# A change to a kernel

A Trainium2 kernel in raw Bass. Each change is traced through the code before it is run; then its result is given, and at the end why.

## The inputs

The reference program's inputs, by name, type and shape:

~~~text
x: float32 [3125, 64]
src: int32 [103125]
dst: int32 [103125]
edge_attr_16: float32 [103125, 16]
edge_attr_64: float32 [103125, 64]
edge_attr_9: float32 [103125, 9]
L0_gnn_W_in: float32 [64, 128]
L0_gnn_b_in: float32 [128]
L0_gnn_eW1: float32 [4, 256, 64]
L0_gnn_eb1: float32 [4, 64]
L0_gnn_eW2: float32 [4, 64, 64]
L0_gnn_eb2: float32 [4, 64]
L0_gnn_nW1: float32 [4, 192, 128]
L0_gnn_nb1: float32 [4, 128]
L0_gnn_nW2: float32 [4, 128, 128]
L0_gnn_nb2: float32 [4, 128]
L0_gnn_W_out: float32 [128, 64]
L0_gnn_b_out: float32 [64]
L1_gnn_Wq: float32 [64, 128]
L1_gnn_Cqk: float32 [64, 9, 128]
L1_gnn_Cv: float32 [64, 9, 128]
L1_gnn_k_w1: float32 [64, 64]
L1_gnn_k_b1: float32 [64]
L1_gnn_k_w2: float32 [64, 128]
L1_gnn_k_b2: float32 [128]
L1_gnn_v_w1: float32 [64, 64]
L1_gnn_v_b1: float32 [64]
L1_gnn_v_w2: float32 [64, 128]
L1_gnn_v_b2: float32 [128]
L1_gnn_W_out: float32 [128, 64]
L1_gnn_W_self: float32 [64, 64]
L1_gnn_gamma: float32 [64]
L1_gnn_beta: float32 [64]
L2_gnn_W1: float32 [144, 64]
L2_gnn_b1: float32 [64]
L2_gnn_W2: float32 [64, 64]
L2_gnn_b2: float32 [64]
L2_gnn_W3: float32 [128, 64]
L2_gnn_b3: float32 [64]
~~~

## The kernel

This version passes the check below. Parts that the changes do not touch are left out, as marked.

~~~python
from contextlib import ExitStack
import concourse.bass as bass
from concourse import mybir
ALU = mybir.AluOpType
ACT = mybir.ActivationFunctionType
AX = mybir.AxisListType
F32 = mybir.dt.float32
BF16 = mybir.dt.bfloat16
I32 = mybir.dt.int32
P = 128
N = 3125
NE = 103125
NB = -(-N // P)
NPAD = NB * P
W = 8
# ... lines 16 to 39 left out
A, S = 16, 9
# ... lines 41 to 61 left out
        self.sem = ctx.enter_context(nc.semaphore("s_" + name))
        self.n = 0
    def at(self, ins, by=1):
        self.n += by
        ins.then_inc(self.sem, by)
# ... lines 67 to 93 left out
def build(nc, x_in, src_in, dst_in, ea16, ea64, ea9, L0_W_in, L0_b_in, L0_eW1, L0_eb1, L0_eW2, L0_eb2, L0_nW1,
# ... lines 95 to 97 left out
    with ExitStack() as ctx:
        signals = {}
        def sig(name):
            if name not in signals:
                signals[name] = Signal(nc, ctx, name)
            return signals[name]
# ... lines 104 to 107 left out
        PS = ctx.enter_context(nc.psum_tensor("psum", [P, 8 * 512], F32))
        bank = [PS[:, b * 512:(b + 1) * 512] for b in range(8)]
# ... lines 110 to 117 left out
        def step(ins):
            done.at(ins)
            dve.wait_ge(done.sem, done.n)
# ... lines 121 to 128 left out
        node_iota = sb("node_iota", [P, P])
        ones = sb("ones", [P, P])
        before = sb("before", [P, P])
# ... lines 132 to 141 left out
        def constants_pool():
            iota_done.at(pool.iota(node_iota[:], [[1, P]], base=0, channel_multiplier=0, allow_small_or_imprecise_dtypes=True))
            iota_done.at(pool.iota(lane[:], [[0, 1]], base=0, channel_multiplier=1, allow_small_or_imprecise_dtypes=True))
        def constants_dve():
# ... lines 146 to 148 left out
            step(dve.tensor_scalar(ident[:], node_iota[:], lane[:, 0:1], None, ALU.is_equal))
            patterns.at(dve.tensor_scalar(table[:, :, F_OTHER], table[:, :, F_OTHER], lane[:, 0:1], float(NB), ALU.add, ALU.mult))
            dve.tensor_scalar(before[:], node_iota[:], lane[:, 0:1], None, ALU.is_gt)
# ... lines 152 to 308 left out
        def count_dve(mine):
            step(dve.tensor_scalar(ibuf[:], mine[:], 7, None, ALU.logical_shift_right))
            step(dve.tensor_copy(bucket[:], ibuf[:]))
            for b in range(NB):
                step(dve.tensor_scalar(member[:], bucket[:], node_iota[:, b:b + 1], 0.0, ALU.is_equal, ALU.add, accum_out=cnt[:, b:b + 1]))
# ... lines 314 to 338 left out
        def ranks_s_dve():
            for b in range(NB):
                r = ranked[b % 2]
                step(dve.tensor_scalar(member[:], bucket[:], node_iota[:, b:b + 1], None, ALU.is_equal))
# ... lines 343 to 378 left out
        def pattern_d_sp():
            sp.wait_ge(patterns.sem, patterns.n)
            sp.nop(nofuse=True)
            filled_d.at(sp.dma_start(wide_rows[:, EC:TILES["d"], :], pattern[:].unsqueeze(1).broadcast_to([P, TILES["d"] - EC, WD])), 16)
        def ends_dve():
            step(dve.tensor_scalar(tile_ends[:], gend[0:1, :], -1.0, 0.0, ALU.add, ALU.max))
        def ends_sp(at):
# ... lines 386 to 388 left out
            for b in range(0, NB, CH):
# ... lines 390 to 392 left out
                for t_ in last:
                    filled_d.at(sp.dma_start(wide_rows[:, bass.ds(t_, 1), :], pattern[:].unsqueeze(1)), 16)
# ... lines 395 to 415 left out
        def digits_of(k, s_):
            i, j = k.i(s_), k.buf(s_)
            dve.tensor_tensor(oh_hi[j][:], iota_ps[:, 0:NB].unsqueeze(1).broadcast_to([P, W, NB]),
                              hi8[:, bass.ds(i * W, W)].unsqueeze(2).broadcast_to([P, W, NB]), ALU.is_equal)
            dve.tensor_tensor(oh_lo[j][:], iota_ps.unsqueeze(1).broadcast_to([P, W, P]),
                              lo8[:, bass.ds(i * W, W)].unsqueeze(2).broadcast_to([P, W, P]), ALU.is_equal).then_inc(digits.sem, 1)
        def columns_dve():
# ... lines 423 to 426 left out
            dve.tensor_copy(iota_ps, node_iota[:])
            dve.tensor_scalar(earlier, node_iota[:], lane[:, 0:1], None, ALU.is_lt)
# ... lines 429 to 498 left out
        def places_pe():
            pe.wait_ge(done.sem, done.n)
            def turn(k):
# ... lines 502 to 511 left out
                if k.live(1):
# ... lines 513 to 517 left out
                    pe.matmul(bank[4][:, 0:(W + 1) * NB], ident[:], snap[1 - j][:, W * NB:(W + 1) * NB].unsqueeze(1).broadcast_to([P, W + 1, NB]),
                              start=True, stop=True, skip_group_check=True)
                    for t in range(W):
                        ins = pe.matmul(bank[4][:, (t + 1) * NB:(W + 1) * NB], oh_lo[j][:, t, :],
                                        oh_hi[j][:, t, :].unsqueeze(1).broadcast_to([P, W - t, NB]), start=False, stop=True, skip_group_check=True)
                    ins.then_inc(prefixed.sem, 1)
            turns(pe, NT8, 2, 5, turn)
        def places_act():
            def turn(k):
                if k.live(1):
# ... lines 528 to 531 left out
                    act.copy(snap[j][:], bank[4][:, 0:(W + 1) * NB]).then_inc(snapped.sem, 1)
# ... lines 533 to 608 left out
        def transpose_nodes(src_t, dst_t):
# ... lines 610 to 618 left out
            def nodes_act():
                for i in range(NCH):
                    act.wait_ge(turned.sem, turned.n + i + 1)
                    act.copy(dst_t[:, i * CHN:(i + 1) * CHN], PS[0:D, i % 2 * 1024:i % 2 * 1024 + CHN]).then_inc(evicted.sem, 1)
# ... lines 623 to 627 left out
        def layernorm(t):
            mean = stat[:].unsqueeze(2).broadcast_to([P, NB, D])
            inv = stat2[:].unsqueeze(2).broadcast_to([P, NB, D])
# ... lines 631 to 674 left out
        def node_products(of, wide):
# ... lines 676 to 680 left out
            def products_dve():
                for i in range(NCH):
                    dve.wait_ge(product.sem, product.n + i + 1)
                    dve.tensor_tensor(
                        ptab[:, i * CH * D:(i + 1) * CH * D].rearrange("p (b f) -> p b f", f=D), out_of(i)[:, :, 0, :],
                        b1[:].unsqueeze(1).broadcast_to([P, CH, D]), ALU.add).then_inc(p_kept.sem, 1)
# ... lines 687 to 697 left out
            def products_act():
                for i in range(NCH):
# ... lines 700 to 702 left out
                    act.copy(rows_of[i % 2], out_of(i)[:, :, 1, :]).then_inc(evicted.sem, 1)
# ... lines 704 to 851 left out
        def factor_pe():
            pe.wait_ge(done.sem, biases_split)
            pe.wait_ge(weights_in.sem, weights_in.n)
            def turn(k):
                if k.t == keys_at:
                    keys_pe("s", table_kept)
                if k.live(5):
# ... lines 859 to 863 left out
                    for h in range(2):
                        pe.matmul(bank[lo + h][:, :], onesb[:], kvb2[:].unsqueeze(1).broadcast_to([3, 2, OKV]), start=True, stop=True)
# ... lines 866 to 885 left out
        def factor_act():
# ... lines 887 to 889 left out
            def turn(k):
# ... lines 891 to 903 left out
                if k.live(5):
# ... lines 905 to 909 left out
                    act.copy(eo[j][:, :, 0:OKV], PS[:, lo * 512:lo * 512 + EW * OKV].rearrange("p (t f) -> p t f", f=OKV)).then_inc(e_out.sem, 1)
                if k.live(4):
                    i, j = k.i(4), k.buf(4)
                    act.wait_ge(e_first.sem, e_first.n + i + 1)
                    if k.has(4, 2):
                        act.wait_ge(e_second.sem, e_second.n + i - 1)
                    act.activation(ehid[j][:], bank[1][:, 0:EW * P], ACT.Relu, bias=kvb1[:, 0:1]).then_inc(e_relu.sem, 1)
                if k.live(3):
                    i, j = k.i(3), k.buf(3)
                    act.wait_ge(e_turned.sem, e_turned.n + i + 1)
                    if k.has(3, 2):
                        act.wait_ge(e_first.sem, e_first.n + i - 1)
                    act.copy(einT[j][:], bank[0][0:D, 0:EW * P]).then_inc(e_turnT.sem, 1)
            turns(act, nf, 5, nf + 5, turn, AHEAD)
        keys_at, records_at = 40, 44
        scatter_s_pool()
        for g in range(4):
            features_sp(g)
            fields_dve(g)
        table_s_sp()
        for g in range(4, 8):
            features_sp(g)
        scatter_d_pool()
        for i in range(AHEAD):
            records_dve(i)
        table_s_dve()
        table_kept = done.n
        for i in range(AHEAD, records_at):
            records_dve(i)
        factor_pe()
        factor_act()
        keys_dve("s", keyt)
        keys_sp("s", keyt)
        for g in range(8, NG):
            features_sp(g)
        for i in range(records_at, nf):
            records_dve(i)
        for x in namesf:
            sig(x).n += nf
        for j in range(AHEAD):
            e_loaded[j].n += 16 * sum(loads[j::AHEAD])
        pre.close()
        kr = [sb(f"kr{j}", [P, W * P], BF16) for j in range(2)]
        oht = sb("oht", [P, W * P])
        oh = sb("oh", [P, W, P])
        z1T = sb("z1T", [HID, CHN])
        last_sh = sb("last_sh", [P, TILES["d"]])
        def net_buffers(of):
            stack = ctx.enter_context(ExitStack())
            def nb(name, shape, dt=F32):
                return stack.enter_context(nc.sbuf_tensor(f"{name}_{of}", shape, dt))
            return (stack, [nb(f"gi{j}", [P, W], I32) for j in range(AHEAD)], [nb(f"gx{j}", [P, W, D]) for j in range(AHEAD)],
                    [nb(f"msg{j}", [P, W * D]) for j in range(2)], nb("h1", [P, W * D]),
                    [nb(f"pre_s{j}", [P, W * D]) for j in range(2)], nb("aggT", [D, NPAD]), [oh, nb("oh_b", [P, W, P])])
        net, gi, gx, msg, h1, pre_s, aggT, ohs = net_buffers("l0")
        chunks = ctx.enter_context(ExitStack())
# ... lines 966 to 971 stand in the diff
            names = ("gi_set", "oht_set", "oh_set", "local_done", "pre_done", "pre_turned", "silu1", "second", "silu2", "summed", "added")
            gi_set, oht_set, oh_set, local_done, pre_done, pre_turned, silu1, second, silu2, summed, added = (sig(x) for x in names)
            keys_in = [sig(f"keys_in{j}") for j in range(2)]
            rows_in = [sig(f"rows_in{j}") for j in range(AHEAD)]
# ... lines 976 to 981 stand in the diff
                        i, j = k.i(0), k.buf(0)
                        if k.has(0, 2):
                            sp.wait_ge(oht_set.sem, oht_set.n + i - 1)
                            sp.nop(nofuse=True)
                        sp.dma_start(kr[j][:], keyrow[o][bass.ds(i * (W * P), W * P)].partition_broadcast(P)).then_inc(keys_in[j].sem, 16)
                        if k.fixed and k.t == 2 and "sp" in opening:
                            opening["sp"]()
                        if feature:
                            if k.has(0, 2):
                                sp.wait_ge(fe_turned.sem, fe_turned.n + i - 1)
                                sp.nop(nofuse=True)
                            sp.dma_start(fe[j][:], slot_rows[:, bass.ds(i * (W * FD), W * FD)]).then_inc(feat_in[j].sem, 16)
                turns(sp, n, depth, lead, turn, AHEAD)
            def messages_pool():
                def turn(k):
                    if k.live(0):
                        i, j = k.i(0), k.buf(0, AHEAD)
                        pool.wait_ge(gi_set.sem, gi_set.n + i + 1)
                        if k.has(0, AHEAD):
                            pool.wait_ge(pre_done.sem, pre_done.n + i - (AHEAD - 1))
                        pool.nop(nofuse=True)
                        for c_ in range(W):
                            if c_ % LEAD == 0 and (c_ or k.has(0, 1)):
                                pool.wait_ge(described.sem, described.n + i * W + (c_ - LEAD))
                                pool.nop(nofuse=True)
                            pool.indirect_dma_start(gx[j][:, c_, :], None, xr, bass.IndirectOffsetOnAxis(ap=gi[j][:, c_:c_ + 1], axis=0),
                                                    engine_sem=described.sem).then_inc(rows_in[j].sem, 16)
                turns(pool, n, depth, lead, turn, AHEAD)
            def messages_pe():
                def turn(k):
                    if k.live(4):
                        i, j = k.i(4), k.buf(4)
                        pe.wait_ge(pre_done.sem, pre_done.n + i + 1)
                        if k.has(4, 1):
                            pe.wait_ge(silu1.sem, silu1.n + i)
                        pe.nop(nofuse=True)
                        for q in range(GT):
                            ins = pe.transpose(bank[1][:, q * P:(q + 1) * P], pre_s[j][:, q * P:(q + 1) * P], ident[:])
                        ins.then_inc(pre_turned.sem, 1)
                    if feature and k.live(3):
                        i, j = k.i(3), k.buf(3)
                        pe.wait_ge(feat_in[j].sem, feat_in[j].n + k.uses(3) * 16)
                        if k.has(3, 1):
                            pe.wait_ge(fe_kept.sem, fe_kept.n + i)
                        pe.nop(nofuse=True)
                        for c_ in range(2):
                            ins = pe.transpose(bank[4][0:4 * FD, c_ * P:(c_ + 1) * P], fe[j][:, c_ * 4 * FD:(c_ + 1) * 4 * FD], ident[:])
                        ins.then_inc(fe_turned.sem, 1)
                    if k.live(3):
                        i, j = k.i(3), k.buf(3)
                        pe.wait_ge(oht_set.sem, oht_set.n + i + 1)
                        if feature:
                            pe.wait_ge(fe_kept.sem, fe_kept.n + i + 1)
                        if k.has(3, 1):
                            pe.wait_ge(pre_done.sem, pre_done.n + i)
                        pe.nop(nofuse=True)
                        local(i).then_inc(local_done.sem, 1)
                    if k.live(4):
# ... lines 1040 to 1043 left out
                        pe.nop(nofuse=True)
                        pe.matmul(bank[2][:, :], onesb[:], b2[:].unsqueeze(1).broadcast_to([3, W, D]), start=True, stop=True)
                        for q in range(GT):
                            ins = pe.matmul(bank[2][:, q * P:(q + 1) * P], h1[:, q * P:(q + 1) * P], w2[:], start=False, stop=True,
                                            skip_group_check=True)
                        ins.then_inc(second.sem, 1)
                    if k.live(5):
                        i, j = k.i(5), k.buf(5)
                        pe.wait_ge(silu2.sem, silu2.n + i + 1)
                        pe.wait_ge(oh_set.sem, oh_set.n + i + 1)
                        if k.has(5, 2):
                            pe.wait_ge(added.sem, added.n + i - 1)
                        pe.nop(nofuse=True)
                        for t in range(W):
                            ins = pe.matmul(sums(j, t // per), msg[j][:, t * D:(t + 1) * D], ohs[j][:, t, :],
                                            start=t % per == 0, stop=(t + 1) % per == 0)
                        ins.then_inc(summed.sem, 1)
                turns(pe, n, depth, lead, turn, AHEAD)
            def messages_act():
                def turn(k):
                    if k.fixed and k.t == 5 and "act" in opening:
                        opening["act"]()
                    if k.live(4):
                        i, j = k.i(4), k.buf(4)
                        act.wait_ge(pre_turned.sem, pre_turned.n + i + 1)
                        if k.has(4, 1):
                            act.wait_ge(second.sem, second.n + i)
                        act.activation(h1[:], bank[1][:, :], ACT.Silu).then_inc(silu1.sem, 1)
                    if feature and k.live(3):
                        i, j = k.i(3), k.buf(3)
                        act.wait_ge(fe_turned.sem, fe_turned.n + i + 1)
                        if k.has(3, 1):
                            act.wait_ge(local_done.sem, local_done.n + i)
                        act.copy(feT[:], bank[4][0:4 * FD, 0:2 * P]).then_inc(fe_kept.sem, 1)
                    if k.live(4):
                        i, j = k.i(4), k.buf(4)
                        act.wait_ge(second.sem, second.n + i + 1)
                        if k.has(4, 2):
                            act.wait_ge(summed.sem, summed.n + i - 1)
                        act.activation(msg[j][:], bank[2][:, :], ACT.Silu).then_inc(silu2.sem, 1)
                turns(act, n, depth, lead, turn, AHEAD)
            def messages_dve():
                def turn(k):
                    if k.live(0):
                        i, j = k.i(0), k.buf(0, AHEAD)
                        if k.has(0, AHEAD):
                            dve.wait_ge(rows_in[j].sem, rows_in[j].n + (k.uses(0, AHEAD) - 1) * (16 * W))
                        dve.tensor_copy(gi[j][:], gidx[o][:, bass.ds(i * W, W)]).then_inc(gi_set.sem, 1)
                    if k.live(3):
                        i, j = k.i(3), k.buf(3)
                        dve.wait_ge(keys_in[j].sem, keys_in[j].n + k.uses(3) * 16)
                        if k.has(3, 1):
                            dve.wait_ge(local_done.sem, local_done.n + i)
                        dve.tensor_scalar(oht[:], kr[j][:], lane[:, 0:1], None, ALU.is_equal).then_inc(oht_set.sem, 1)
                    if k.live(5):
                        i, j = k.i(5), k.buf(5)
# ... lines 1100 to 1106 stand in the diff
                        dve.wait_ge(summed.sem, summed.n + i + 1)
                        if k.has(6, 1):
                            dve.wait_ge(added.sem, added.n + i)
                        dve.nop(nofuse=True)
                        for h, b in enumerate(blocks_of(dve, o, i)):
                            a = aggT[:, bass.ds(b * P, P)]
                            ins = dve.tensor_tensor(a, a, sums(j, h), ALU.add)
                            if h < ng - 1:
                                ins.then_inc(part_added.sem, 1)
                                dve.wait_ge(part_added.sem, part_added.n + i * (ng - 1) + (h + 1))
                                dve.nop(nofuse=True)
                        ins.then_inc(added.sem, 1)
                    if k.live(3):
                        i, j, r = k.i(3), k.buf(3), k.buf(3, AHEAD)
                        dve.wait_ge(local_done.sem, local_done.n + i + 1)
                        dve.wait_ge(rows_in[r].sem, rows_in[r].n + k.uses(3, AHEAD) * (16 * W))
                        if k.has(3, 2):
                            dve.wait_ge(pre_turned.sem, pre_turned.n + i - 1)
                        dve.tensor_tensor(pre_s[j][:], bank[0][:, :], gx[r][:, :, :].rearrange("p t f -> p (t f)"), ALU.add).then_inc(pre_done.sem, 1)
                turns(dve, n, depth, lead, turn, AHEAD)
            part_added = sig("part_added")
            sum_banks = ((5, 6), (3, 7))
            def sums(j, h):
                return bank[sum_banks[j][h // 4]][0:D, h % 4 * P:(h % 4 + 1) * P]
# ... lines 1131 to 1136 stand in the diff
            messages_act()
            messages_dve()
            for x in names:
                sig(x).n += n
            part_added.n += n * (ng - 1)
            described.n += n * W
            if feature:
                fe_turned.n += n
                fe_kept.n += n
            for j in range(AHEAD):
                rows_in[j].n += 16 * W * len(range(j, n, AHEAD))
            for j in range(2):
                keys_in[j].n += 16 * len(range(j, n, 2))
                if feature:
                    feat_in[j].n += 16 * len(range(j, n, 2))
            if feature:
                join()
        def blocks_of(eng, o, i, tiles=W):
            ng = tiles // PER[o]
            return nc.values_load_multi_w_load_instructions(
                blk[o][0:1, bass.ds(i * ng, ng)], engines=[eng.engine], min_val=0, max_val=NB - 1,
                skip_runtime_bounds_check_because="each counts those of the NB - 1 inner block ends that lie at or before its group")[1]
        def gather_p(i):
            bl = blocks_of(pe, "s", i)
            for t in range(W):
                ins = pe.matmul(bank[0][:, t * D:(t + 1) * D], oht[:, t * P:(t + 1) * P],
                                ptab[:, bass.ds(bl[t // PER["s"]] * D, D)], start=True, stop=True)
            return ins
        qsts = [qst, qst_b]
        z1s = [z1T, hcur]
        kept_in = [sig(f"kept_in{j}") for j in range(2)]
        def layer(l):
            last = l + 1 == LAYERS
            def while_edges_sp():
                if l:
                    features_out_sp(l)
                    node_weights_sp(l)
                if not last:
                    product_weights_sp(l + 1)
            def while_edges_act():
                if not last:
                    chunk_in_act(l + 1)
            def sums_first():
                step(dve.memset(aggT[:], 0.0))
            def chunk_first():
                chunk_dve(l)
                chunk_pe(l)
                chunk_act(l)
                pe.wait_ge(chunk_kept.sem, chunk_kept.n)
                pe.nop(nofuse=True)
            edge_messages("s", gather_p, opening={"sp": while_edges_sp, "chunk": chunk_first if l else sums_first,
                                                  "act": while_edges_act})
            node_stage(l, last)
        def node_stage(l, last):
            added = sig("added")
            z_silu, z2_done, h_set, formed, p_kept, summed_up = (sig(x) for x in ("z_silu", "z2", "h_set", "formed", "p_kept", "x_added"))
# ... lines 1193 to 1240 left out
            def stage_act():
# ... lines 1242 to 1248 left out
                def evict(i):
# ... lines 1250 to 1252 left out
                    act.copy(qsts[i % 2][:], next_ps[:, :, 1, :]).then_inc(evicted.sem, 1)
# ... lines 1254 to 1262 left out
            def stage_dve():
# ... lines 1264 to 1271 left out
                def keep(i):
                    dve.wait_ge(formed.sem, formed.n + i + 1)
                    dve.tensor_tensor(ptab[:, i * CH * D:(i + 1) * CH * D].rearrange("p (b f) -> p b f", f=D), next_ps[:, :, 0, :],
                                      b1[:].unsqueeze(1).broadcast_to([P, CH, D]), ALU.add).then_inc(p_kept.sem, 1)
                def add(i):
# ... lines 1277 to 1280 left out
                    step(dve.tensor_tensor(s_, s_, b_out[:].unsqueeze(1).broadcast_to([P, CH, D]), ALU.add))
# ... lines 1282 to 1314 left out
        chunk_in, chunk_read, chunk_turned, chunk_kept = sig("chunk_in"), sig("chunk_read"), sig("chunk_turned"), sig("chunk_kept")
# ... lines 1316 to 1343 left out
        def chunk_pe(l):
            pe.wait_ge(chunk_in.sem, chunk_in.n)
            kept = chunk_kept.n
            for m, h, g0, ng in chunk_banks(l):
                if m >= 4:
                    pe.wait_ge(chunk_kept.sem, kept + m - 3)
# ... lines 1350 to 1354 left out
        def chunk_act(l):
            turned = chunk_turned.n - len(list(chunk_banks(l)))
            act.wait_ge(features_out.sem, features_out.n)
            for m, h, g0, ng in chunk_banks(l):
                act.wait_ge(chunk_turned.sem, turned + m + 1)
                chunk_kept.at(act.copy(turnedc[h][:, g0 * P:(g0 + ng) * P], bank[4 + m % 4][0:GT * FD, 0:ng * P]))
        def features_out_sp(l):
            sp.wait_ge(chunk_kept.sem, chunk_kept.n)
# ... lines 1363 to 1468 left out
        def q_act():
            for i in range(NCH):
                act.wait_ge(product.sem, product.n + i + 1)
                at = i % 2 * 1024
                act.copy(qtab[:, i * CHN:(i + 1) * CHN], PS[:, at:at + CHN]).then_inc(evicted.sem, 1)
# ... lines 1474 to 1592 left out
        def logits_act():
            def turn(k):
# ... lines 1595 to 1607 left out
                if k.live(4):
# ... lines 1609 to 1611 left out
                    act.copy(attall[:, bass.ds(i * (GT * H), GT * H)], att[j][:]).then_inc(s1["att_kept"].sem, 1)
                if k.live(1):
# ... lines 1614 to 1616 left out
                    for h in range(2):
                        for q in range(SQ):
                            ins = act.copy(xT2[j][q * DQ:(q + 1) * DQ, h, :], bank[0][h * DQ:(h + 1) * DQ, :])
# ... lines 1620 to 1732 left out
        def rows1_act():
            for q in range(MQ // 4):
                act.wait_ge(rows_turned1.sem, rows_turned1.n + q + 1)
                act.copy(lrow[:, q * 4 * P:(q + 1) * 4 * P], bank[q % 4][:, :]).then_inc(rows_kept1.sem, 1)
# ... lines 1737 to 1768 left out
            step(dve.tensor_copy(carry[:], bank[5][:, 0:1]))
        def back1_pe():
            pe.wait_ge(done.sem, done.n)
            pe.nop(nofuse=True)
            for q in range(MQ // 4):
                if q >= 4:
                    pe.wait_ge(less_set.sem, less_set.n + q - 3)
                    pe.nop(nofuse=True)
                for m in range(4):
                    ins = pe.transpose(bank[q % 4][:, m * P:(m + 1) * P], lrow[:, (q * 4 + m) * P:(q * 4 + m + 1) * P], ident[:])
                ins.then_inc(back_turned.sem, 1)
        def back1_dve():
            for q in range(MQ // 4):
                dve.wait_ge(back_turned.sem, back_turned.n + q + 1)
                for m in range(4):
                    a = by_tile[:, q * 4 + m, :, :]
                    ins = dve.tensor_tensor(a, a, bank[q % 4][:, m * P:(m + 1) * P].rearrange("p (h k) -> p h k", k=KQ), ALU.subtract)
                ins.then_inc(less_set.sem, 1)
        def exp_act():
            act.wait_ge(less_set.sem, less_set.n + MQ // 4)
            for c in range(4):
                part_ = attall[:, c * TILES["d"] * H // 4:(c + 1) * TILES["d"] * H // 4]
                act.activation(part_, part_, ACT.Exp).then_inc(ex_set.sem, 1)
        nodes_sp()
        rows1_dve()
        dve.wait_ge(loaded.sem, loaded.n)
        rows1_pe()
        rows1_act()
        split_bias(b2r[:], b2[:], b2w)
        cuts_dve()
        dve.wait_ge(rows_kept1.sem, rows_kept1.n + MQ // 4)
        forward()
        step(dve.tensor_copy(ends[:, 0:1], run[:, LQ - 1:LQ]))
        across(1)
        forward()
        step(dve.memset(carry[:], -BIG))
        backward()
        step(dve.tensor_copy(ends[:, 0:1], lrow[:, 0:1]))
        across(-1)
        backward()
        back1_pe()
        back1_dve()
        exp_act()
        for x in (rows_turned1, rows_kept1, back_turned, less_set):
            x.n += MQ // 4
        ex_set.n += 4
        join()
        loop3.close()
        acc, acc_odd = t1("acc", [P, NB * AW]), t1("acc_odd", [P, NB * AW])
        dve.memset(acc[:], 0.0)
        dve.memset(acc_odd[:], 0.0)
        loop2 = ExitStack()
        def t3(name, shape, dt=F32):
            return loop2.enter_context(nc.sbuf_tensor(name, shape, dt))
        v_in = [t3(f"v_in{j}", [P, W, H * HD]) for j in range(AHEAD)]
        msg1 = [t3(f"amsg{j}", [P, W, AW]) for j in range(2)]
# ... lines 1825 to 1830 stand in the diff
        s1 = {x: sig(x) for x in names2}
        acc_set = sig("part_added")
        v_here = [sig(f"v_here{j}") for j in range(AHEAD)]
        depth2, lead2 = 3, 8
        def psum_of(j, t):
            b = 1 + 3 * j + t // 3
            return PS[:, b * 512 + t % 3 * AW:b * 512 + (t % 3 + 1) * AW]
        def sums_sp():
            def turn(k):
                if k.live(0):
                    i, r = k.i(0), k.buf(0, AHEAD)
                    upto(sp, "msg_set", k, 0, AHEAD)
                    sp.nop(nofuse=True)
                    sp.dma_start(v_in[r][:].rearrange("p t f -> p (t f)"), vtab[:, bass.ds(i * (W * H * HD), W * H * HD)]).then_inc(v_here[r].sem, 16)
            turns(sp, G2, depth2, lead2, turn, AHEAD)
        def sums_pe():
            def turn(k):
                if k.live(2):
                    i, j = k.i(2), k.buf(2)
                    upto(pe, "oh1_set", k, 2)
                    upto(pe, "msg_set", k, 2)
                    upto(pe, "exs", k, 2)
                    if k.has(2, 2):
                        pe.wait_ge(acc_set.sem, acc_set.n + (i - 1) * W)
                    pe.nop(nofuse=True)
                    for t in range(W):
                        ins = pe.matmul(psum_of(j, t), ohs2[j][:, t, :], msg1[j][:, t, :], start=True, stop=True)
                    ins.then_inc(s1["summed1"].sem, 1)
            turns(pe, G2, depth2, lead2, turn, AHEAD)
        def sums_act():
            def turn(k):
                if k.live(1):
                    i, j = k.i(1), k.buf(1)
                    upto(act, "summed1", k, 1, 2)
                    act.nop(nofuse=True)
                    act.copy(msg1[j][:, :, 0:H * (HD + 1)].rearrange("p t (h d) -> p t h d", h=H)[:, :, :, HD],
                             attall[:, bass.ds(i * (W * H), W * H)].rearrange("p (t h) -> p t h", h=H)).then_inc(s1["exs"].sem, 1)
            turns(act, G2, depth2, lead2, turn, AHEAD)
        def sums_pool():
            def turn(k):
                if k.live(1):
                    i, j, r = k.i(1), k.buf(1), k.buf(1, AHEAD)
                    upto(pool, "summed1", k, 1, 2)
                    pool.wait_ge(v_here[r].sem, v_here[r].n + k.uses(1, AHEAD) * 16)
                    pool.tensor_tensor(
                        msg1[j][:, :, 0:H * (HD + 1)].rearrange("p t (h d) -> p t h d", h=H)[:, :, :, 0:HD],
                        v_in[r][:].rearrange("p t (h d) -> p t h d", h=H),
                        attall[:, bass.ds(i * (W * H), W * H)].rearrange("p (t h) -> p t h", h=H).unsqueeze(3).broadcast_to([P, W, H, HD]),
                        ALU.mult).then_inc(s1["msg_set"].sem, 1)
            turns(pool, G2, depth2, lead2, turn, AHEAD)
        def sums_dve():
            def turn(k):
                if k.live(1):
# ... lines 1884 to 1890 stand in the diff
                    upto(dve, "summed1", k, 3)
                    dve.nop(nofuse=True)
                    for t, b in enumerate(blocks_of(dve, "d", i)):
                        a = (acc, acc_odd)[t % 2][:, bass.ds(b * AW, AW)]
                        if t >= 2 or k.has(3, 1):
                            dve.wait_ge(acc_set.sem, acc_set.n + i * W + t - 1)
                            dve.nop(nofuse=True)
                        dve.tensor_tensor(a, a, psum_of(j, t), ALU.add).then_inc(acc_set.sem, 1)
            turns(dve, G2, depth2, lead2, turn, AHEAD)
        sums_sp()
        sums_pe()
        sums_act()
        sums_pool()
        sums_dve()
        for x in names2:
            s1[x].n += G2
        acc_set.n += G2 * W
        for j in range(AHEAD):
            v_here[j].n += 16 * len(range(j, G2, AHEAD))
        join()
        loop2.close()
        att_o = t1("att_o", [P, NB, D])
        den = t1("den", [P, CH * H])
        upd, updT = hcur, z1T
        av = acc[:].rearrange("p (b w) -> p b w", w=AW)
        upd_set = sig("upd_set")
        def update1_dve():
            step(dve.tensor_tensor(acc[:], acc[:], acc_odd[:], ALU.add))
            dve.tensor_copy(deg[:], av[:, :, AW - 1])
            for i in range(NCH):
                a4 = av[:, i * CH:(i + 1) * CH, 0:AW - 1].rearrange("p b (h d) -> p b h d", h=H)
                step(dve.tensor_scalar(den[:].rearrange("p (b h) -> p b h", h=H), a4[:, :, :, HD], 1e-16, None, ALU.add))
                step(dve.reciprocal(den[:], den[:]))
                if i:
                    dve.wait_ge(turned.sem, turned.n + i)
                for b in range(CH):
                    ins = dve.tensor_tensor(
                        upd[:, b * P:(b + 1) * P].rearrange("p (h d) -> p h d", h=H), a4[:, b, :, 0:HD],
                        den[:, b * H:(b + 1) * H].unsqueeze(2).broadcast_to([P, H, HD]), ALU.mult)
                ins.then_inc(upd_set.sem, 1)
                if i:
                    dve.wait_ge(product.sem, product.n + i)
                dve.tensor_copy(xcc[:], xT[:, i * CHN:(i + 1) * CHN]).then_inc(copied.sem, 1)
                dve.wait_ge(product.sem, product.n + i + 1)
                step(dve.tensor_copy(att_o[:, i * CH:(i + 1) * CH, :], bank[2][:, 0:CH * D].rearrange("p (b f) -> p b f", f=D)))
        def update1_pe():
            for i in range(NCH):
                pe.wait_ge(upd_set.sem, upd_set.n + i + 1)
                if i:
                    pe.wait_ge(evicted.sem, evicted.n + i)
                pe.nop(nofuse=True)
                for b in range(CH):
                    ins = pe.transpose(PS[:, b * P:(b + 1) * P], upd[:, b * P:(b + 1) * P], ident[:])
                ins.then_inc(turned.sem, 1)
                pe.wait_ge(evicted.sem, evicted.n + i + 1)
                pe.wait_ge(copied.sem, copied.n + i + 1)
# ... lines 1947 to 1952 left out
        def update1_act():
            for i in range(NCH):
# ... lines 1955 to 1957 left out
                act.copy(updT[:], PS[:, 0:CHN]).then_inc(evicted.sem, 1)
# ... lines 1959 to 1974 left out
        step(dve.tensor_tensor(att_o[:], att_o[:], mu[:].unsqueeze(1).broadcast_to(across), ALU.subtract))
# ... lines 1976 to 1987 left out
        step(dve.tensor_tensor(att_o[:], att_o[:], part[:].unsqueeze(1).broadcast_to(across), ALU.mult))
        step(dve.tensor_tensor(att_o[:], att_o[:], beta[:].unsqueeze(1).broadcast_to(across), ALU.add))
# ... lines 1990 to 1992 left out
        net, gi, gx, msg, h1, pre_s, aggT, ohs = net_buffers("l2")
# ... lines 1994 to 2007 left out
            sd_done.at(act.activation(dinv[:], dinv[:], ACT.Sqrt))
            dve.wait_ge(sd_done.sem, sd_done.n)
            step(dve.reciprocal(dinv[:], dinv[:]))
            step(dve.tensor_tensor(dinv[:], dinv[:], some[:], ALU.mult))
        def gather_p_features(i):
            bl = blocks_of(pe, "d", i)
            for c_ in range(2):
                for half in range(2):
                    at = (2 * c_ + half) * P
                    pe.matmul(bank[0][:, at:at + P], feT[:, c_ * P:(c_ + 1) * P], w1e[half],
                              start=at == 0, stop=True, skip_group_check=True)
            for t in range(W):
                ins = pe.matmul(bank[0][:, t * D:(t + 1) * D], oht[:, t * P:(t + 1) * P],
                                ptab[:, bass.ds(bl[t // PER["d"]] * D, D)], start=False, stop=True, skip_group_check=True)
            return ins
        edge_messages("d", gather_p_features, feature=True, opening={"chunk": degrees})
        biased, silu_done = sig("biased"), sig("silu_done")
        qs = [qst, qst_c]
        def update2_dve():
            def bias(i):
                dve.wait_ge(product.sem, product.n + i + 1)
                dve.tensor_tensor(qs[i % 2][:], bank[i % 2][:, 0:CH * D].rearrange("p (b f) -> p b f", f=D),
                                  b3[:].unsqueeze(1).broadcast_to([P, CH, D]), ALU.add).then_inc(biased.sem, 1)
            def add(i):
                dve.wait_ge(silu_done.sem, silu_done.n + i + 1)
                s_ = xn[:, i * CH:(i + 1) * CH, :]
                step(dve.tensor_tensor(s_, s_, qs[i % 2][:], ALU.add))
            bias(0)
            for i in range(1, NCH):
                bias(i)
                add(i - 1)
            add(NCH - 1)
        def update2_pe():
            for i in range(NCH):
                if i >= 2:
                    pe.wait_ge(biased.sem, biased.n + i - 1)
                for b in range(CH):
                    o, mine = bank[i % 2][:, b * D:(b + 1) * D], slice(i * CHN + b * P, i * CHN + (b + 1) * P)
                    pe.matmul(o, xT[:, mine], w3a, start=True, stop=False)
                    ins = pe.matmul(o, aggT[:, mine], w3b, start=False, stop=True)
                ins.then_inc(product.sem, 1)
        def update2_act():
            for i in range(NCH):
                act.wait_ge(biased.sem, biased.n + i + 1)
                act.activation(qs[i % 2][:], qs[i % 2][:], ACT.Silu).then_inc(silu_done.sem, 1)
        update2_dve()
        update2_pe()
        update2_act()
        for x in (product, biased, silu_done):
            x.n += NCH
        layernorm(xn)
        cv3 = conv[:].rearrange("p (b f) -> p b f", f=D)
        dinv_b = dinv[:].unsqueeze(2).broadcast_to([P, NB, D])
        step(dve.tensor_tensor(sq[:], xn[:], dinv_b, ALU.mult))
        sp.wait_ge(done.sem, done.n)
        sp.nop(nofuse=True)
# ... lines 2064 to 2069 stand in the diff
        gi_set, oh_set, summed, added = (sig(x) for x in names3)
        tile_added = sig("part_added")
        rows_in3 = [sig(f"rows_in{j}") for j in range(AHEAD)]
        def conv_pool():
            def turn(k):
                if k.live(0):
                    i, j = k.i(0), k.buf(0, AHEAD)
                    pool.wait_ge(gi_set.sem, gi_set.n + i + 1)
                    if k.has(0, AHEAD):
                        pool.wait_ge(summed.sem, summed.n + i - (AHEAD - 1))
                    pool.nop(nofuse=True)
                    for c_ in range(W):
                        if c_ % LEAD == 0 and (c_ or k.has(0, 1)):
                            pool.wait_ge(described.sem, described.n + i * W + (c_ - LEAD))
                            pool.nop(nofuse=True)
                        pool.indirect_dma_start(gx[j][:, c_, :], None, xr, bass.IndirectOffsetOnAxis(ap=gi[j][:, c_:c_ + 1], axis=0),
                                                engine_sem=described.sem).then_inc(rows_in3[j].sem, 16)
            turns(pool, n3, 4, 6, turn, AHEAD)
        def conv_pe():
            def turn(k):
                if k.live(3):
                    i, j, b = k.i(3), k.buf(3, AHEAD), k.buf(3)
                    pe.wait_ge(oh_set.sem, oh_set.n + i + 1)
                    pe.wait_ge(rows_in3[j].sem, rows_in3[j].n + k.uses(3, AHEAD) * (16 * W))
                    if k.has(3, 2):
                        pe.wait_ge(added.sem, added.n + i - 1)
                    pe.nop(nofuse=True)
                    for t in range(W):
                        ins = pe.matmul(bank[b][:, t * D:(t + 1) * D], ohs[b][:, t, :], gx[j][:, t, :], start=True, stop=True)
                    ins.then_inc(summed.sem, 1)
            turns(pe, n3, 4, 6, turn, AHEAD)
        def conv_dve():
            def turn(k):
                if k.live(0):
                    i, j = k.i(0), k.buf(0, AHEAD)
                    if k.has(0, AHEAD):
                        dve.wait_ge(rows_in3[j].sem, rows_in3[j].n + (k.uses(0, AHEAD) - 1) * (16 * W))
                    dve.tensor_copy(gi[j][:], gidx["d"][:, bass.ds(i * W, W)]).then_inc(gi_set.sem, 1)
                if k.live(3):
                    i, b = k.i(3), k.buf(3)
# ... lines 2110 to 2116 stand in the diff
                    dve.wait_ge(summed.sem, summed.n + i + 1)
                    if k.has(4, 1):
                        dve.wait_ge(added.sem, added.n + i)
                    dve.nop(nofuse=True)
                    for t, b in enumerate(blocks_of(dve, "d", i)):
                        a = conv[:, bass.ds(b * D, D)]
                        ins = dve.tensor_tensor(a, a, bank[j][:, t * D:(t + 1) * D], ALU.add)
                        if t < W - 1:
                            ins.then_inc(tile_added.sem, 1)
                            dve.wait_ge(tile_added.sem, tile_added.n + i * (W - 1) + (t + 1))
                            dve.nop(nofuse=True)
                    ins.then_inc(added.sem, 1)
            turns(dve, n3, 4, 6, turn, AHEAD)
        conv_pool()
        conv_pe()
        conv_dve()
        for x in names3:
            sig(x).n += n3
        tile_added.n += n3 * (W - 1)
        for j in range(AHEAD):
            rows_in3[j].n += 16 * W * len(range(j, n3, AHEAD))
        join()
        step(dve.tensor_tensor(cv3, cv3, dinv_b, ALU.mult))
        step(dve.tensor_tensor(xn[:], xn[:], cv3, ALU.add))
        layernorm(xn)
        result = sig("keys_out")
        result.at(sp.dma_start(out[0:(NB - 1) * P, :].rearrange("(b p) f -> p b f", p=P), xn[:, 0:NB - 1, :]), 16)
        result.at(sp.dma_start(out[(NB - 1) * P:N, :], xn[0:N - (NB - 1) * P, NB - 1, :]), 16)
        sp.wait_ge(result.sem, result.n)
        sp.nop(nofuse=True)
        join()
IN = ["x", "src", "dst", "edge_attr_16", "edge_attr_64", "edge_attr_9",
      "L0_gnn_W_in", "L0_gnn_b_in", "L0_gnn_eW1", "L0_gnn_eb1", "L0_gnn_eW2", "L0_gnn_eb2", "L0_gnn_nW1",
      "L0_gnn_nb1", "L0_gnn_nW2", "L0_gnn_nb2", "L0_gnn_W_out", "L0_gnn_b_out", "L1_gnn_Wq", "L1_gnn_Cqk",
      "L1_gnn_Cv", "L1_gnn_k_w1", "L1_gnn_k_b1", "L1_gnn_k_w2", "L1_gnn_k_b2", "L1_gnn_v_w1", "L1_gnn_v_b1",
      "L1_gnn_v_w2", "L1_gnn_v_b2", "L1_gnn_W_out", "L1_gnn_W_self", "L1_gnn_gamma", "L1_gnn_beta",
      "L2_gnn_W1", "L2_gnn_b1", "L2_gnn_W2", "L2_gnn_b2", "L2_gnn_W3", "L2_gnn_b3"]
def kernel(**inputs):
    import numpy as np
    import concourse.bacc as bacc
    from concourse.bass_utils import run_bass_kernel_spmd
    nc = bacc.Bacc("TRN2", target_bir_lowering=False, num_devices=1)
    arrays, args = {}, []
    for name in IN:
        a = np.ascontiguousarray(inputs[name])
        arrays["in_" + name] = a
        args.append(nc.dram_tensor("in_" + name, a.shape, mybir.dt.from_np(a.dtype), kind="ExternalInput").ap())
    args.append(nc.dram_tensor("out_0", (N, D), F32, kind="ExternalOutput").ap())
    build(nc, *args)
    r = run_bass_kernel_spmd(nc, [arrays], core_ids=[0])
    return r.results[0]["out_0"]
~~~

## The check

Each version is built for the chip and then run in the instruction-level simulator with its race detector on. The run must end, and the outputs must be finite and agree with the reference within bounds. A version can fail by a data race, a semaphore race, a deadlock, NaN or inf, wrong values, a read of memory that it has not written, or a refusal by the build. The simulator fills memory that was never written with NaN and refuses most reads of bytes that still belong to an earlier tile.

## Change 1, to the kernel above

~~~diff
--- before.py
+++ after.py
@@ -966,6 +966,7 @@
         chunk = [chunks.enter_context(nc.sbuf_tensor(f"chunk{j}", [P, CHUNK, FD], F32)) for j in range(2)]
         turnedc = [chunks.enter_context(nc.sbuf_tensor(f"turnedc{j}", [GT * FD, CHUNK // GT * P], F32)) for j in range(2)]
         qst_b = chunks.enter_context(nc.sbuf_tensor("qst_b", [P, CH, D], F32))
+        iota_kept = sig("iota_kept")
         def edge_messages(o, local, feature=None, opening={}):
             n, per = TILES[o] // W, PER[o]
             ng = W // per
@@ -976,6 +977,12 @@
             feat_in = [sig(f"feat_in{j}") for j in range(2)]
             fe_turned, fe_kept = sig("fe_turned"), sig("fe_kept")
             depth, lead = 6, 8
+            counting = node_iota[:] if feature else bank[4][:, 0:P]
+            def iota_act():
+                if chunk_kept.n:
+                    act.wait_ge(chunk_kept.sem, chunk_kept.n)
+                iota_kept.at(act.copy(counting, node_iota[:]))
+                dve.wait_ge(iota_kept.sem, iota_kept.n)
             def messages_sp():
                 def turn(k):
                     if k.live(0):
@@ -1100,7 +1107,7 @@
                         if k.has(5, 2):
                             dve.wait_ge(summed.sem, summed.n + i - 1)
                         dve.tensor_tensor(
-                            ohs[j][:], node_iota[:].unsqueeze(1).broadcast_to([P, W, P]),
+                            ohs[j][:], counting.unsqueeze(1).broadcast_to([P, W, P]),
                             key[o][:, bass.ds(i * W, W)].unsqueeze(2).broadcast_to([P, W, P]), ALU.is_equal).then_inc(oh_set.sem, 1)
                     if k.live(6):
                         i, j = k.i(6), k.buf(6)
@@ -1131,6 +1138,8 @@
             join()
             if "chunk" in opening:
                 opening["chunk"]()
+            if not feature:
+                iota_act()
             messages_sp()
             messages_pool()
             messages_pe()
@@ -1825,6 +1834,8 @@
         ohs2 = [oh, t3("oh_c", [P, W, P])]
         for j in range(2):
             dve.memset(msg1[j][:], 1.0)
+        iota1 = bank[0][:, 0:P]
+        step(dve.tensor_copy(iota1, node_iota[:]))
         join()
         G2 = TILES["d"] // W
         names2 = ["oh1_set", "msg_set", "exs", "summed1"]
@@ -1884,7 +1895,7 @@
                     i, j = k.i(1), k.buf(1)
                     upto(dve, "summed1", k, 1, 2)
                     dve.tensor_tensor(
-                        ohs2[j][:], node_iota[:].unsqueeze(1).broadcast_to([P, W, P]),
+                        ohs2[j][:], iota1.unsqueeze(1).broadcast_to([P, W, P]),
                         key["d"][:, bass.ds(i * W, W)].unsqueeze(2).broadcast_to([P, W, P]), ALU.is_equal).then_inc(s1["oh1_set"].sem, 1)
                 if k.live(3):
                     i, j = k.i(3), k.buf(3)
@@ -2064,6 +2075,8 @@
         loaded.at(sp.dma_start(xr.rearrange("(b p) f -> p b f", p=P), sq[:]), 16)
         sp.wait_ge(loaded.sem, loaded.n)
         sp.nop(nofuse=True)
+        iota3 = bank[2][:, 0:P]
+        step(dve.tensor_copy(iota3, node_iota[:]))
         join()
         n3 = TILES["d"] // W
         names3 = ("gi_set", "oh_set", "summed", "added")
@@ -2110,7 +2123,7 @@
                     if k.has(3, 2):
                         dve.wait_ge(summed.sem, summed.n + i - 1)
                     dve.tensor_tensor(
-                        ohs[b][:], node_iota[:].unsqueeze(1).broadcast_to([P, W, P]),
+                        ohs[b][:], iota3.unsqueeze(1).broadcast_to([P, W, P]),
                         key["d"][:, bass.ds(i * W, W)].unsqueeze(2).broadcast_to([P, W, P]), ALU.is_equal).then_inc(oh_set.sem, 1)
                 if k.live(4):
                     i, j = k.i(4), k.buf(4)
~~~

### Trace

1. The diff, hunk by hunk.
 - Hunk 1 creates the semaphore `iota_kept`.
 - Hunk 2 adds `counting` (`node_iota[:]` with features, else `bank[4][:, 0:P]`) and `iota_act`: an ACT wait on `chunk_kept`, an ACT copy, a DVE wait.
 - Hunk 3 makes the one-hot `ohs[j]` compare read `counting`.
 - Hunk 4 calls `iota_act()` after the `chunk` opening when there is no feature.
 - Hunk 5 adds `iota1 = bank[0][:, 0:P]`, filled by a DVE copy under `step` before `join()`. Hunk 6 reads it for `ohs2[j]`.
 - Hunk 7 adds `iota3 = bank[2][:, 0:P]`, filled the same way. Hunk 8 reads it for `ohs[b]`.

2. Operand legality. Each copy writes 128 fp32 values, 512 bytes, at the start of a 2 KiB bank, from SBUF `node_iota`. The Trainium skill's PSUM page lets ScalarE and VectorE write 4-byte dtypes there, so both copies are legal. Each changed `tensor_tensor` has the iota from PSUM and `key[...]`. If `key` sits in SBUF there is one PSUM tensor input, within the same page's limit. Over the trips `key[o][:, bass.ds(...)]` spans all slots of `o`, and `PS` is one tensor over all eight banks, so `key` cannot be a PSUM tensor of its own. The output is SBUF. The values 0 to 127 are exact in fp32, so `is_equal` sees the same numbers as before.

3. Names. `iota_act` reads `chunk_kept`, assigned in `build` after `node_stage` is defined. Is it bound before the first call? `layer(0)` uses `chunk_in_act`, among the helpers placed with those signals, and `chunk_first` already reads `chunk_kept` the same way. The call of `layer` is in left-out lines; its need for those helpers puts it later. `iota_act` is a local function defined before its call.

4. Which banks does `edge_messages("s")` use in its loop? `gather_p` writes bank 0. The transposes of `pre_s` write bank 1, and `second` writes bank 2. `sum_banks = ((5, 6), (3, 7))`: even trips use 5 and 6, odd trips 3 and 7. The only loop writes to bank 4 are the `fe` transposes under `if feature`. For `"s"` the default is `feature=None`, so those are absent and bank 4 is untouched on every trip. With `feature=True`, `counting` is `node_iota[:]` and `iota_act` is not called, so the `fe`/`feT` traffic meets no reader of an iota in bank 4.

5. Layer 0 start. `join()` stands unconditionally above the opening. `sums_first` only memsets `aggT`. If `chunk_kept.n` is 0 there are no counted chunk copies to wait for; if a chunk round was emitted earlier, the wait is to its full count. ACT copies, `iota_kept.at` raises the count to 1, and DVE waits for 1. The wait is queued before `messages_dve()`, so the first read, in trip 5 at `k.live(5)`, follows the completed write.

6. Layer 1 start. `chunk_first` issues `chunk_pe(l)`, which writes banks 4 to 7, bank 4 at m = 0, 4, 8. `chunk_act` waits `turned + m + 1`, reads `bank[4 + m % 4]` and increments `chunk_kept`. Could the iota copy overtake or collide with a transpose? ACT waits for the full `chunk_kept.n`. The last chunk copy waited for the last `chunk_turned`, which by the Trainium skill's tensor page follows all earlier matmuls, since these complete in program order. All PE writes and all ACT reads of bank 4 are therefore finished before the iota write. After that PE goes to the message loop, which never touches bank 4. That is closed by `act.wait_ge(chunk_kept.sem, chunk_kept.n)`.

7. Is there a cycle in these waits? DVE waits on `iota_kept`; ACT waits on its own chunk copies; these wait on PE; PE waits on `chunk_in` and `chunk_kept`. Any DVE part, `chunk_dve(l)`, is queued before the new DVE wait. `features_out` comes from SP work queued during the previous edges. Nothing in the chain needs a later DVE instruction. Only ACT increments `iota_kept`, one per `"s"` call, and DVE waits for each exact value before the next one, so no other increment can meet a wait.

8. The tail of `edge_messages("s")` has no `join()`, since that is under `if feature`. Can `node_stage` overwrite bank 4 while DVE still reads it? The last `ohs` compare, i = n-1, increments `oh_set` to its final count. PE at `k.live(5)` executes `pe.wait_ge(oh_set.sem, oh_set.n + i + 1)` before its last sums. Every PE instruction of `node_stage` is queued behind that wait, so any PE write to bank 4 is after the last read. The left-out lines hold the stage's ACT and DVE code; DVE's own follows its reads in a strict FIFO. The printed ACT copy of the stage only reads PSUM, from `next_ps`, to write `qsts`. A consumer of a PE product there is behind PE, thus behind the same wait. An ACT access to bank 4 that waits on nothing from PE cannot be excluded from the printed lines, but none is visible. The next layer refills bank 4 only after a new `join()`.

9. The attention sums. Before hunk 5 the banks 0 to 3 were used by `back1_pe` and read by `back1_dve`, which both precede the `join()` before `loop3.close()`. DVE then writes bank 0, `step` waits for it, and another `join()` follows. In the loop `b = 1 + 3 * j + t // 3`: j = 0 gives banks 1, 1, 1, 2, 2, 2, 3, 3 and j = 1 gives 4, 4, 4, 5, 5, 5, 6, 6. Bank 0 is never touched. `sums_act` and `sums_pool` work on SBUF only. A `join()` ends the loop before `update1_pe` transposes into `PS[:, b * P:...]`, bank 0 included. The last read is therefore safe.

10. The convolution. The feature call ends with `join()`, so its bank 2 use is over. `update2_pe` writes `bank[i % 2]`, banks 0 and 1 only, and DVE reads those. DVE then writes bank 2 and waits through `step`, before `join()`. `conv_pe` writes `bank[b]` with `b = k.buf(3)`, a two-way index: trip 0 bank 0, trip 1 bank 1, the last trip 0 or 1. Its width is W * D = 512 columns, exactly one bank, so no write spills from bank 1 into bank 2. The inner loop rebinding of `b` in `conv_dve` comes after the one-hot, and `iota3` is fixed beforehand.

11. Written bits. ACT and DVE writes leave `has_written` unchanged. Could a later accumulation add onto the iota? Matmuls into bank 0 after the sums begin with transposes in `update1_pe`, which do not accumulate, or with `start=True`, as in `gather_p_features`. Bank 2 is not written by PE again in the printed code. Bank 4 is next written by chunk transposes or `fe` transposes, which take no sum from old data.

12. Space and resources. SBUF does not grow; PSUM was already allocated whole. One semaphore is added, and the Trainium skill gives 256 per core. The total in use cannot be formed with so many names left out; the reuse of names such as `part_added` hints at thrift but shows no limit reached.

13. Weighing. No fault follows from the printed lines. The riskiest access is the ACT copy into bank 4 after the chunk transposes, closed by the full `chunk_kept` wait, with the read side at the tail closed by PE's wait on `oh_set`. Residual doubt lies in unseen `node_stage` lines and the semaphore total. The expected result is a pass.

Verdict before the run: it passes the check (chance of passing: 90 in 100).

### Result

The version passed the check. It also gave the right result on a Trainium2 chip.

## Why change 1 passed

A near version failed with a data race:

~~~text
RaceCondition: Single-core race (core 0)
WRITE(psum) without proper synchronization with prior op READ(psum) which is Activation instruction #1569, but this WRITE is only synchronized with Activation instructions through #1566.
Prior Instruction I-19913 : ACT TensorCopy wait:S[s_chunk_turned]>=17 out=[dt.float32@turnedc1_set+3584:[[4480, 112], [1, 512]]] in=[dt.float32@psum_set+2048:[[4096, 112], [1, 512]]]  update:S[s_chunk_kept]++1
Current Instruction I-19918 : ACT TensorCopy out=[dt.float32@psum_set+2048:[[4096, 128], [1, 128]]] in=[dt.float32@node_iota_set:[[128, 128], [1, 128]]]  update:S[s_iota_kept]++1
~~~

From that version to this one:

~~~diff
--- before.py
+++ after.py
@@ -980,4 +980,6 @@
             counting = node_iota[:] if feature else bank[4][:, 0:P]
             def iota_act():
+                if chunk_kept.n:
+                    act.wait_ge(chunk_kept.sem, chunk_kept.n)
                 iota_kept.at(act.copy(counting, node_iota[:]))
                 dve.wait_ge(iota_kept.sem, iota_kept.n)
~~~

The place most easily broken is the start of a later `"s"` call, where `opening["chunk"]` runs `chunk_act`. It reads `bank[4 + m % 4]`, and `iota_act` then writes `counting`, that is `bank[4][:, 0:P]`, on the same engine.

The near version had no wait there. Its message names the pair. I-19913, a chunk copy, reads PSUM at +2048, which is 4 * 512 and so bank 4. It waits for `s_chunk_turned` >= 17 and increments `s_chunk_kept`. I-19918, the iota copy, writes the same offset with no wait. The message counts ACT instructions as synchronized only through #1566, while the read is #1569.

The rule comes from the message: being queued later on ACT does not order a write after an earlier ACT read of the same bytes. The added `act.wait_ge(chunk_kept.sem, chunk_kept.n)` waits for every chunk copy counted so far, that read included. `if chunk_kept.n:` skips it where no chunk copy has been counted.

At the reading end, PE waits on `oh_set` up to the last one-hot before its last sums, so later PE writes follow the compares. Banks 0 and 2 are filled under `step` before a `join()`, and their loops use other banks.

The trace in hindsight. The forecast was right, and step 6 decided it with the full `chunk_kept` wait.

Step 6 is false in "bank 4 at m = 0, 4, 8": the message shows a bank 4 read waiting for `s_chunk_turned` >= 17, likely m = 16, so the list stops short. The wait covers it all the same.

Step 11 is false in "Bank 4 is next written by chunk transposes or `fe` transposes": after each `"s"` call `node_stage` writes bank 4 first, in left-out lines, with `start=True`, so nothing is added onto the iota; `sums_pe` also writes bank 4 for j = 1, as step 9 itself lists.

Step 8 is too weak in "DVE's own follows its reads in a strict FIFO": the message reports just such a pair on ACT, a read and a later write on one queue, as a race, so queue order alone would not clear a DVE write to bank 4.

Steps 2, 3, 7, 8 and 12 leaned on left-out lines: where `key` lives, when `layer` is called, `chunk_dve`, the rest of `node_stage`, and the semaphore total. The pass shows no fault from them in the simulator, and the chip run gave the right result.

To carry over. When a constant is parked in a PSUM bank by an engine that has just read that bank, check for a semaphore wait on those reads' completion, an explicit drain or a `join()` between them, even though reads and write sit on one engine's queue.
